# A change to a kernel

A Trainium2 kernel in raw Bass. Each change is traced through the code before it is run; then its result is given, and at the end why.

## The inputs

From the reference program:

~~~python
kernel_name = 'mk_adaln_d1_jaxref_r8_b1b5b4'
~~~

The reference program's inputs, by name, type and shape:

~~~text
L0_attn_x: float32 [4, 1024, 128]
L0_attn_ln_gamma: float32 [128]
L0_attn_ln_beta: float32 [128]
L0_attn_W_in: float32 [512, 128]
L0_attn_conv_w: float32 [256, 1, 4]
L0_attn_conv_b: float32 [256]
L0_attn_W_out: float32 [128, 256]
L0_attn_A: float32 [16, 16]
L0_attn_Bm: float32 [16, 256]
L0_attn_Cm: float32 [16, 256]
L0_ffn_router_w1: float32 [128, 128]
L0_ffn_router_w2: float32 [128, 16]
L0_ffn_w1: float32 [16, 128, 256]
L0_ffn_w2: float32 [16, 128, 256]
L0_ffn_w3: float32 [16, 256, 128]
L0_c: float32 [4, 128]
L0_wmod: float32 [128, 768]
~~~

## The kernel

This version passes the check below. Parts that the changes do not touch are left out, as marked.

~~~python
from contextlib import ExitStack
import concourse.bass as bass
from concourse import mybir
F32 = mybir.dt.float32
BF16 = mybir.dt.bfloat16
U32 = mybir.dt.uint32
I32 = mybir.dt.int32
ALU = mybir.AluOpType
ACT = mybir.ActivationFunctionType
P = 128
STEPS = 8
LN_EPS = 1e-5
CAPACITY = 32
CONV_TAPS = 4
LOWEST = -3.4028234e38
class Order:
    def __init__(self, eng, sem):
        self.eng, self.sem, self.at = eng, sem, 0
    def after(self, ins):
        self.at += 1
        ins.then_inc(self.sem, 1)
        self.eng.wait_ge(self.sem, self.at)
def adaln_block(nc, x, vectors, w_mod, w_in_t, w_in_x, w_out_t, a_pair, c_m, b_m_t, router_w1,
                router_w2, w1, w2, w3, out):
    B, L, D = x.shape
    CH = L // STEPS
    INNER = w_in_t.shape[1] // 2
    M = INNER // P
    S = a_pair.shape[0]
    E, _, DFF = w1.shape
    FH = DFF // P
    G = 4
    NG = E // G
    HALF = STEPS // 2
    W = HALF * CH
    UNITS = 2 * B
    FFN_BUFS = 3
    SLOTS = 8
    PAD = (STEPS - 1) * S
    assert CH == P and D == P and M == 2 and STEPS * S == P and G * CAPACITY == P and W == 512
    assert B == 4 and CH == 2 * STEPS * STEPS and E <= 32
    x_rows = x.rearrange("b (c j) d -> b c (j d)", j=STEPS)
    out_rows = out.rearrange("b (c j) d -> b c (j d)", j=STEPS)
    norm_rows = nc.dram_tensor("norm_rows", [B * L, D], F32, kind="Internal").ap()
    norm_by_chunk = norm_rows.rearrange("(b c j) d -> b c (j d)", b=B, j=STEPS)
    with ExitStack() as ctx:
        def sb(name, shape, dt=F32):
            return ctx.enter_context(nc.sbuf_tensor(name, shape, dt))
        def sem(name):
            return ctx.enter_context(nc.semaphore(name))
        bank = [ctx.enter_context(nc.psum_tensor(f"bank{i}", [P, W], F32)) for i in range(8)]
# ... lines 52 to 60 left out
        conv_w = vec[:, 8:16]
# ... lines 62 to 89 left out
        carry1 = sb("carry1", [S, B, CH])
        xs = sb("xs", [P, B, STEPS, D])
        hs = sb("hs", [P, B, STEPS, D])
        xhat = sb("xhat", [P, STEPS, D])
        xn = sb("xn", [P, STEPS, D])
        xn_t = sb("xn_t", [P, 2, STEPS, CH])
        u = sb("u", [P, M, STEPS, CH + 1])
        conv = sb("conv", [P, M, B, STEPS * CH])
        gate_z = sb("gate_z", [P, M, B, STEPS * CH])
        y = sb("y", [P, 2, M, W])
        early = y[:, :, :, :].rearrange("p a m t -> p (a m t)")
        wmod = early[:, 0:6 * D]
        cond_rows = early[:, 6 * D:(6 + B) * D].rearrange("p (b t) -> p b t", b=B)
# ... lines 103 to 107 left out
        routed = xs
        st1 = sb("st1", [P, STEPS, 6])
        st2 = sb("st2", [P, STEPS, 6])
        mean_var = sb("mean_var", [P, STEPS, 2])
        neg_mean = sb("neg_mean", [P, 3, B, STEPS])
        neg_shift = sb("neg_shift", [P, 3, B, STEPS])
        var = sb("var", [P, 3, B, STEPS])
        rstd = sb("rstd", [P, 3, B, STEPS])
        CH2 = CH // 2
        logits = sb("logits", [P, CH2, STEPS])
        left = xn[:, 0:HALF, :].rearrange("p j d -> p (j d)")
        exps = xhat[:, 0:HALF, :].rearrange("p j d -> p (j d)")
        found = sb("found", [P, 2 * CAPACITY])
        found_at = sb("found_at", [P, CAPACITY], U32)
        neg_max = sb("neg_max", [P, 2])
        half_max = sb("half_max", [P, 2])
        half_sum = sb("half_sum", [P, 2])
# ... lines 125 to 137 left out
        def over(base, at, dt, *shape):
            n = 1
            for d in shape:
                n *= d
            flat = base[:, :, :, :].rearrange("p m b t -> p (m b t)")
            size = 2 if dt == BF16 else 4
            ap = flat[:, at // 4:(at + n * size) // 4]
            ap = ap if dt == F32 else ap.bitcast(dt)
            names = "abcdef"[:len(shape)]
            return ap.rearrange(f"p ({' '.join(names)}) -> p {' '.join(names)}",
                                **dict(zip(names[1:], shape[1:]))), at + n * size
# ... lines 149 to 151 left out
        silu_g, at = over(gate_z, at, F32, FFN_BUFS, FH * P)
        hidden = xn_t[:, 1].rearrange("p (q f) t -> p q f t", q=G)
        value, at = over(gate_z, at, F32, B, D)
        rest, at = over(gate_z, at, F32, B, D)
        parts, at = over(gate_z, at, BF16, NG, 3, B, D)
        in_x = [sem(f"in_x{b}") for b in range(B)]
        in_vec, in_wmod, in_win, in_winx, in_wout, in_a, in_bm = (
            sem(n) for n in ("in_vec", "in_wmod", "in_win", "in_winx", "in_wout", "in_a", "in_bm"))
        in_c, in_r1, in_r2 = sem("in_c"), sem("in_r1"), sem("in_r2")
        in_expert = [sem(f"in_expert{i}") for i in range(SLOTS)]
        const_ready = sem("const_ready")
        pool_order, dve_order, act_order = sem("pool_order"), sem("dve_order"), sem("act_order")
        ones_ready = sem("ones_ready")
# ... lines 165 to 183 left out
        sc_mm, sc_read, y_ready = sem("sc_mm"), sem("sc_read"), sem("y_ready")
        out_mm, x1_ready = sem("out_mm"), sem("x1_ready")
        xhat3_ready, stored = sem("xhat3_ready"), [sem("stored0"), sem("stored1")]
        tr3_done, h2_ready, router_mm, routed_ready = (
            sem("tr3_done"), sem("h2_ready"), sem("router_mm"), sem("routed_ready"))
        logits_mm, logits_ready = sem("logits_mm"), sem("logits_ready")
        found_ready, other_mm, merged = sem("found_ready"), sem("other_mm"), sem("merged")
        max_ready, exp_ready, top_ready, weights_ready = (
            sem("max_ready"), sem("exp_ready"), sem("top_ready"), sem("weights_ready"))
        slots_mm, slots_ready = sem("slots_mm"), sem("slots_ready")
        picked_in = [sem(f"picked_in{g}") for g in range(NG)]
        ptr_done, pickt_ready = sem("ptr_done"), sem("pickt_ready")
        ffn_mm, silu_g_ready, hidden_ready = sem("ffn_mm"), sem("silu_g_ready"), sem("hidden_ready")
# ... lines 197 to 206 left out
        logit_bank, other_bank = bank[5], bank[6]
# ... lines 208 to 211 left out
        H_READY = [[1, None]] + [[2 * b, 2 * b + 1] for b in range(1, B)]
        POW = (0, 5, 8)
        block = ctx.enter_context(nc.Block())
        @block.sync
        def _(sp):
            sp.dma_start(vec[:, :], vectors).then_inc(in_vec, 16)
            sp.dma_start(xs[:, 0], x_rows[0]).then_inc(in_x[0], 16)
            sp.dma_start(wmod[:, :], w_mod).then_inc(in_wmod, 16)
            sp.dma_start(apair[:, :, :], a_pair).then_inc(in_a, 16)
            sp.dma_start(win_t[:, :], w_in_t).then_inc(in_win, 16)
            sp.dma_start(xs[:, 1], x_rows[1]).then_inc(in_x[1], 16)
            sp.dma_start(bm_t[:, :, :], b_m_t).then_inc(in_bm, 16)
            sp.dma_start(win_x[:, :, :], w_in_x).then_inc(in_winx, 16)
            for b in range(2, B):
                sp.dma_start(xs[:, b], x_rows[b]).then_inc(in_x[b], 16)
            sp.dma_start(wout_t[:, :, :], w_out_t).then_inc(in_wout, 16)
            sp.dma_start(r1[:, :], router_w1).then_inc(in_r1, 16)
            sp.wait_ge(const_ready, 4)
            for j in range(STEPS):
                sp.dma_start(c_block[S * j:S * (j + 1), j, :], c_m).then_inc(in_c, 16)
            sp.dma_start(r2[:, 0, 0:E], router_w2).then_inc(in_r2, 16)
            sp.dma_start(r2[:, 1, E:2 * E], router_w2).then_inc(in_r2, 16)
            def load_expert(e):
                s = e % SLOTS
                sp.dma_start(experts[:, s, 0:DFF], w1[e]).then_inc(in_expert[s], 16)
                sp.dma_start(experts[:, s, DFF:2 * DFF], w2[e]).then_inc(in_expert[s], 16)
                sp.dma_start(experts[:, s, 2 * DFF:].rearrange("p (f d) -> p f d", f=FH), w3[e]).then_inc(
                    in_expert[s], 16)
            for e in range(SLOTS):
                load_expert(e)
            for n in range(UNITS):
                b, hf = n // 2, n % 2
                sp.wait_ge(xhat3_ready, n + 1)
                sp.dma_start(norm_by_chunk[b][:, hf * W:(hf + 1) * W],
                             xhat3[:, hf].rearrange("p j d -> p (j d)")).then_inc(stored[hf], 16)
            for e in range(SLOTS, E):
                if e % G == 0:
                    sp.wait_ge(eout_mm, (e - SLOTS) // G + 1)
                load_expert(e)
            for n in range(UNITS):
                b, hf = n // 2, n % 2
                sp.wait_ge(final_ready, n + 1)
                sp.dma_start(out_rows[b][:, hf * W:(hf + 1) * W],
                             hs[:, b, hf * HALF:(hf + 1) * HALF, :].rearrange("p j d -> p (j d)")
                             ).then_inc(out_stored, 16)
            sp.wait_ge(out_stored, 16 * UNITS)
        @block.gpsimd
        def _(pool):
            order = Order(pool, pool_order)
            order.after(pool.memset(ident[:, :], 0.0))
            pool.affine_select(out=ident[:, :], in_=ident[:, :], compare_op=ALU.not_equal, fill=1.0, base=0,
                               pattern=[[-1, P]], channel_multiplier=1).then_inc(const_ready, 1)
            pool.memset(minus_half[:, :], -0.5).then_inc(const_ready, 1)
            def power(kind, b, j0, n, count=None):
                if count is not None:
                    pool.wait_ge(var_ready, count)
                r = rstd[:, kind, b, j0:j0 + n]
                ins = pool.tensor_tensor(r, var[:, kind, b, j0:j0 + n], minus_half[:, 0:n], ALU.pow)
                if kind != 1:
                    order.after(ins)
                    ins = pool.tensor_tensor(neg_shift[:, kind, b, j0:j0 + n], neg_mean[:, kind, b, j0:j0 + n], r,
                                             ALU.mult)
                ins.then_inc(rstd_ready, 1)
            pool.memset(r2[:, :, :], 0.0).then_inc(const_ready, 1)
            pool.memset(c_block[:, :, :], 0.0).then_inc(const_ready, 1)
            pool.wait_ge(const_ready, 2)
            power(0, 0, 0, STEPS, 1)
            pool.memset(into_pad[:, 0:PAD], 0.0).then_inc(const_ready, 1)
            pool.memset(last_pad[:, :, 0:PAD], 0.0).then_inc(const_ready, 1)
            order.after(pool.memset(select_last[:, :], 0.0))
            pool.affine_select(out=select_last[:, :], in_=select_last[:, :], compare_op=ALU.not_equal,
                               fill=1.0, base=PAD, pattern=[[-1, P]], channel_multiplier=1
                               ).then_inc(const_ready, 1)
            pool.memset(u[:, :, :, 0:1], 0.0).then_inc(const_ready, 1)
            pool.memset(carry2[:, :, 0:1], 0.0).then_inc(const_ready, 1)
            pool.memset(carry1[:, :, 0:1], 0.0).then_inc(const_ready, 1)
            def per_row(table, b, n):
                return table[:, b, 0:D].unsqueeze(1).to_broadcast([P, n, D])
            def modulated(b):
                pool.wait_ge(mod_ready, b + 1)
                for hf in range(1 if b == 0 else 2):
                    pool.wait_ge(xhat_ready, 2 * b + hf + 1)
                    tiles = slice(hf * HALF, (hf + 1) * HALF)
                    order.after(pool.tensor_tensor(hs[:, b, tiles], xhat[:, tiles, :], per_row(scale_a, b, HALF),
                                                   ALU.mult))
                    pool.tensor_tensor(hs[:, b, tiles], hs[:, b, tiles], per_row(shift_a, b, HALF), ALU.add
                                       ).then_inc(h_ready, 1)
            def base(b):
                pool.wait_ge(xn_ready, 2 * (b + 1))
                pool.wait_ge(gates_ready, 1)
                order.after(pool.tensor_tensor(hs[:, b], hs[:, b], per_row(gates, b, STEPS), ALU.mult))
                pool.tensor_tensor(hs[:, b], hs[:, b], xs[:, b], ALU.add).then_inc(base_ready, 1)
            modulated(0)
            power(0, 1, 0, STEPS, VAR1[1])
# ... lines 306 to 346 left out
        def _(act):
            def norm(kind, dst, src, b, j0, n, ready):
                act.wait_ge(rstd_ready, ready)
                for j in range(n):
                    ins = act.activation(dst(j), src(j), ACT.Identity, scale=rstd[:, kind, b, j0 + j:j0 + j + 1],
                                         bias=neg_shift[:, kind, b, j0 + j:j0 + j + 1])
                return ins
            def first_norm(b, hf):
                if b == 1 and hf == 1:
                    act.wait_ge(h0_ready, 1)
                elif b > 0:
                    act.wait_ge(h_ready, H_READY[b - 1][hf])
                norm(0, lambda j: xhat[:, hf * HALF + j, :], lambda j: xs[:, b, hf * HALF + j, :], b, hf * HALF,
                     HALF, VAR1[b]).then_inc(xhat_ready, 1)
            def transposed(b):
                for hf in range(2):
                    act.wait_ge(tr_done, 2 * b + hf + 1)
                    if b > 1:
                        act.wait_ge(xz_mm, 8 * (b - 1))
                    act.activation(xn_t[:, b % 2, hf * HALF:(hf + 1) * HALF, :], tr_bank[hf][:, :],
                                   ACT.Identity, scale=gamma, bias=beta).then_inc(xnt_ready, 1)
            def silu_conv(b, m):
                act.wait_ge(conv_done, 2 * b + m + 1)
                act.activation(conv[:, m, b], conv[:, m, b], ACT.Silu).then_inc(silu_done, 1)
            def power_step(r, k):
                n = 1 << k
                act.wait_ge(pow_mm, POW[r] + k + 1)
                ins = act.activation(powers[:, r, (n + 1) * S:(2 * n + 1) * S], small_bank[0:S, 0:n * S], ACT.Copy)
                if n == 4 and r < 2:
                    act.activation(powers[:, r + 1, S:2 * S], small_bank[0:S, 3 * S:4 * S], ACT.Copy)
                    ins = act.activation(plain[:, r + 1, 0, :], small_bank[0:S, 4 * S:5 * S], ACT.Copy)
                elif n < 4:
                    ins = act.activation(plain[:, r, k + 1, :], small_bank[0:S, n * S:(n + 1) * S], ACT.Copy)
                ins.then_inc(pow_ready, 1)
# ... lines 381 to 392 left out
            act.activation(mod_b[:, 1, :], small_bank[:, B:2 * B], ACT.Identity, bias=1.0
                           ).then_inc(mod_ready, 1)
            act.wait_ge(const_ready, 1)
            act.wait_ge(in_a, 16)
            for r in range(3):
                act.activation(powers[:, r, 0:S], ident[0:S, 0:S], ACT.Copy)
            act.activation(powers[:, 0, S:2 * S], apair[:, 1, :], ACT.Copy)
            act.activation(plain[:, 0, 0, :], apair[:, 0, :], ACT.Copy).then_inc(pow_ready, 1)
            for k in range(3):
                power_step(0, k)
            first_norm(1, 0)
            first_norm(1, 1)
            act.wait_ge(pow_mm, 4)
            act.activation(bin_w[:, :], small_bank[0:S, 0:D], ACT.Copy).then_inc(pow_ready, 1)
            act.wait_ge(pow_mm, 5)
            act.activation(into_pad[:, PAD:], small_bank[:, 0:P], ACT.Copy).then_inc(pow_ready, 1)
            transposed(0)
            for b in range(B):
                n = 8 * b
                for m in range(M):
                    for hf in range(2):
                        n += 1
                        act.wait_ge(xz_mm, n)
                        if b == 0:
                            act.wait_ge(const_ready, 8)
                        else:
                            act.wait_ge(conv_done, 2 * (b - 1) + m + 1)
                        src = xz_bank[(n - 1) % 4]
                        act.activation(u[:, m, hf * HALF:(hf + 1) * HALF, 1:],
                                       src[:, :].rearrange("p (j c) -> p j c", c=CH), ACT.Copy)
                        act.activation(conv[:, m, b, hf * W:(hf + 1) * W], src[:, :], ACT.Identity,
                                       scale=conv_w[:, CONV_TAPS * (m + 1) - 1:CONV_TAPS * (m + 1)],
                                       bias=conv_b[:, m:m + 1]).then_inc(xz_read, 1)
                        if b in (1, 2) and m + hf == 1:
                            power_step(b, m)
                    if b + 2 < B:
                        first_norm(b + 2, m)
                for k in range(2 * M):
# ... lines 431 to 437 left out
                    if b == 2 and k == 2:
                        act.wait_ge(pow_mm, 12)
                        act.activation(last_pad[:, 0, PAD:], small_bank[:, 0:P], ACT.Copy)
                        act.activation(last_pad[:, 1, PAD:], small_bank[:, P:2 * P], ACT.Copy).then_inc(pow_ready, 1)
                    if b + 1 < B and k == 1:
                        transposed(b + 1)
# ... lines 444 to 448 left out
            def third_norm(k):
                b, hf = k // 2, k % 2
                if k >= 2:
                    act.wait_ge(tr3_done, k - 1)
                    act.wait_ge(stored[hf], 16 * (k // 2))
                norm(2, lambda j: xhat3[:, hf, j, :], lambda j: hs[:, b, hf * HALF + j, :], b, hf * HALF, HALF,
                     2 * B + k + 1).then_inc(xhat3_ready, 1)
            def second_modulation(k):
                b, hf = k // 2, k % 2
                act.wait_ge(tr3_done, k + 1)
                if k >= 2:
                    act.wait_ge(router_mm, k - 1)
                act.activation(h2_t[:, hf, :], tr3_bank[hf][:, :], ACT.Identity, scale=mod_b[:, 1, b:b + 1],
                               bias=mod_b[:, 0, b:b + 1]).then_inc(h2_ready, 1)
            def router_silu(k):
                b, hf = k // 2, k % 2
                act.wait_ge(router_mm, k + 1)
                act.wait_ge(base_ready, B)
                act.activation(routed[:, b, hf * HALF:(hf + 1) * HALF, :],
                               router_bank[hf][:, :].rearrange("p (j c) -> p j c", c=CH), ACT.Silu
                               ).then_inc(routed_ready, 1)
# ... lines 470 to 478 left out
            router_silu(UNITS - 3)
            third_norm(UNITS - 1)
            second_modulation(UNITS - 1)
            router_silu(UNITS - 2)
            router_silu(UNITS - 1)
            act.wait_ge(max_ready, 1)
            act.activation(exps, logits[:, :, :].rearrange("p c j -> p (c j)"), ACT.Exp, bias=neg_max[:, 0:1],
                           accum_out=half_sum[:, 0:1]).then_inc(exp_ready, 1)
            act.wait_ge(max_ready, 2)
            act.activation(e_top[:, :], best[:, :], ACT.Exp, bias=neg_max[:, 1:2], accum_out=exp_top[:, 0:1])
            act.activation(half_part[:, :], half_max[:, :], ACT.Exp, bias=neg_max[:, 1:2]).then_inc(exp_ready, 1)
            def chosen_norm(g):
                act.wait_ge(ptr_done, g + 1)
                if g >= 2:
                    act.wait_ge(ffn_mm, G * (g - 1))
                for b in range(B):
                    ins = act.activation(picked_t[:, g % 2, :, b, :],
                                         ptr_bank[:, b * P:(b + 1) * P].rearrange("p (q c) -> p q c", q=G),
                                         ACT.Identity, scale=mod_b[:, 1, b:b + 1], bias=mod_b[:, 0, b:b + 1])
                ins.then_inc(pickt_ready, 1)
            def part(g, i):
                if i == 0:
                    act.wait_ge(value_ready, g + 1)
                    act.activation(parts[:, g, 0], value, ACT.Copy).then_inc(hi_ready, 1)
                elif i == 1:
                    act.wait_ge(rest_ready, 2 * g + 1)
                    act.activation(parts[:, g, 1], rest, ACT.Copy).then_inc(mid_ready, 1)
                else:
                    act.wait_ge(rest_ready, 2 * g + 2)
                    act.activation(parts[:, g, 2], rest, ACT.Copy).then_inc(lo_ready, 1)
            chosen_norm(0)
            for e in range(E):
# ... lines 511 to 526 left out
        def _(pe):
# ... lines 528 to 536 left out
            def power_product(r, k):
                tb, n = powers[:, r, :], 1 << k
                pe.wait_ge(pow_ready, POW[r] + k + 1)
                pe.matmul(small_bank[0:S, 0:n * S], plain[:, r, k, :], tb[:, S:(n + 1) * S], start=True, stop=True)
                pe.matmul(small_bank[0:S, n * S:(n + 1) * S], tb[:, n * S:(n + 1) * S], plain[:, r, k, :],
                          start=True, stop=True).then_inc(pow_mm, 1)
# ... lines 543 to 591 left out
            for b in range(B):
# ... lines 593 to 601 left out
                def take_bank(n):
                    if n >= 4:
                        pe.wait_ge(xz_read, n - 3)
                    elif n == 0:
                        pe.wait_ge(raw_ready, B)
                    return xz_bank[n % 4]
                def x_part(m, hf):
                    pe.wait_ge(xnt_ready, 2 * b + hf + 1)
                    pe.matmul(take_bank(n)[:, :], win_t[:, m * P:(m + 1) * P],
                              xn_t[:, b % 2, hf * HALF:(hf + 1) * HALF, :], start=True, stop=True
                              ).then_inc(xz_mm, 1)
# ... lines 613 to 632 left out
                for k in range(2 * M):
# ... lines 634 to 640 left out
                    if b == 2 and k == 2:
                        pe.wait_ge(pow_ready, 12)
                        pe.wait_ge(const_ready, 7)
                        for r in (1, 2):
                            ins = pe.matmul(small_bank[:, (r - 1) * P:r * P], select_last[:, :],
# ... lines 646 to 651 left out
            pe.wait_ge(in_c, 16 * STEPS)
            pe.wait_ge(xz_read, 8 * B - 2)
            def logits_of(batches):
                for h in range(2):
                    for b in batches:
                        ins = pe.matmul(logit_bank[32 * b:32 * b + 32, :], r2[:, h, :],
                                        routed[:, b, :, h * (CH // 2):(h + 1) * (CH // 2)], start=(h == 0),
                                        stop=(h == 1))
                return ins
            def normalised(k):
                pe.wait_ge(xhat3_ready, k + 1)
                if k >= 2:
                    pe.wait_ge(h2_ready, k - 1)
                for j in range(HALF):
                    ins = pe.transpose(tr3_bank[k % 2][:, j * P:(j + 1) * P], xhat3[:, k % 2, j, :], ident[:, :])
                ins.then_inc(tr3_done, 1)
            def router(k):
                pe.wait_ge(h2_ready, k + 1)
                pe.wait_ge(in_r1, 16)
                if k >= 2:
                    pe.wait_ge(routed_ready, k - 1)
                pe.matmul(router_bank[k % 2][:, :], r1[:, :], h2_t[:, k % 2, :], start=True, stop=True
                          ).then_inc(router_mm, 1)
# ... lines 675 to 730 left out
            def pick_transposes(g):
                pe.wait_ge(picked_in[g], 16 * B)
                if g >= 1:
                    pe.wait_ge(pickt_ready, g)
                for b in range(B):
                    ins = pe.transpose(ptr_bank[:, b * P:(b + 1) * P], picked[:, g, b, :], ident[:, :])
                ins.then_inc(ptr_done, 1)
            def expert_out(g):
                pe.wait_ge(hidden_ready, G * (g + 1))
                if g >= 1:
                    pe.wait_ge(value_ready, g)
                for b in range(B):
                    for f in range(FH):
                        for q in range(G):
                            s = (g * G + q) % SLOTS
                            w3_s = experts[:, s, 2 * DFF + f * D:2 * DFF + (f + 1) * D]
                            ins = pe.matmul(eout_bank[32 * q:32 * q + 32, b * D:(b + 1) * D],
                                            hidden[:, q, f, b * CAPACITY:(b + 1) * CAPACITY], w3_s,
                                            start=(f == 0), stop=(f == FH - 1))
                ins.then_inc(eout_mm, 1)
            def scatter(n, g):
                b, hf = n // 2, n % 2
                pe.wait_ge(onehot_ready, B * (g + 1))
                pe.wait_ge(lo_ready, g + 1)
                for k in range(HALF):
                    j = hf * HALF + k
                    for i in range(3):
                        ins = pe.matmul(scatter_bank[n][:, k * D:(k + 1) * D],
                                        onehot[:, g, b, j * CH:(j + 1) * CH], parts[:, g, i, b, :],
                                        start=(g == 0 and k == 0 and i == 0),
                                        stop=(g == NG - 1 and k == HALF - 1 and i == 2))
                return ins
            EARLY, AHEAD = 3, 5
            pick_transposes(0)
            for e in range(E):
# ... lines 766 to 773 left out
                    for f in range(FH):
                        at = half * DFF + f * P
                        ins = pe.matmul(ffn_bank[e % FFN_BUFS][:, (half * FH + f) * P:(half * FH + f + 1) * P],
                                        experts[:, s, at:at + P], picked_t[:, g % 2, q], start=True,
                                        stop=True)
                ins.then_inc(ffn_mm, 1)
                if q == 0 and g >= 1:
                    expert_out(g - 1)
                if q == 1 and g + 1 < NG:
                    pick_transposes(g + 1)
                if q == G - 1 and g >= 2:
                    for n in range(EARLY):
                        scatter(n, g - 2)
            expert_out(NG - 1)
            for n in range(AHEAD):
                if n == EARLY:
# ... lines 790 to 792 left out
            for n in range(AHEAD):
                scatter(n, NG - 1).then_inc(scatter_mm, 1)
            pe.wait_ge(value_ready, NG)
            for n in range(AHEAD, UNITS):
                for g in range(NG):
                    ins = scatter(n, g)
                ins.then_inc(scatter_mm, 1)
        @block.vector
        def _(dve):
            order = Order(dve, dve_order)
            dve.memset(ones[:, :], 1.0).then_inc(ones_ready, 1)
            def ln_stats(kind, src, stats, b, j0, n):
                for j in range(n):
                    if kind == 1 and j % HALF == 0:
                        if b == 0 and j == HALF:
                            dve.wait_ge(h0_ready, 1)
                        else:
                            dve.wait_ge(h_ready, H_READY[b][j // HALF])
                    ins = dve.bn_stats(stats[:, j, :], src(j))
                order.after(ins)
                for j in range(n):
                    ins = dve.bn_aggr(mean_var[:, j, :], stats[:, j, :])
                order.after(ins)
                dve.tensor_scalar(neg_mean[:, kind, b, j0:j0 + n], mean_var[:, 0:n, 0], -1.0, None, ALU.mult)
                dve.tensor_scalar(var[:, kind, b, j0:j0 + n], mean_var[:, 0:n, 1], LN_EPS, None, ALU.add
                                  ).then_inc(var_ready, 1)
            def second_norm(b):
                dve.wait_ge(rstd_ready, VAR2[b])
                if b > 0:
                    dve.wait_ge(tr_done, 2 * b)
                for j in range(STEPS):
                    ins = dve.tensor_scalar(xn[:, j, :], hs[:, b, j, :], neg_mean[:, 1, b, j:j + 1],
                                            rstd[:, 1, b, j:j + 1], ALU.add, ALU.mult)
                    if j % HALF == HALF - 1:
                        ins.then_inc(xn_ready, 1)
            def stats_a(b):
                dve.wait_ge(in_x[b], 16)
                ln_stats(0, lambda j: xs[:, b, j, :], st1, b, 0, STEPS)
            def conv_tap(b, m, s):
                if s == 1:
                    dve.wait_ge(xz_read, 8 * b + 2 * m + 2)
                else:
                    dve.wait_ge(tap_done, 2 * (2 * b + m) + s - 1)
                acc = conv[:, m, b].rearrange("p (j c) -> p j c", c=CH)
                w = conv_w[:, CONV_TAPS * (m + 1) - 1 - s:CONV_TAPS * (m + 1) - s]
                dve.scalar_tensor_tensor(out=acc[:, s:, :], in0=u[:, m, 0:STEPS - s, 1:], scalar=w,
                                         in1=acc[:, s:, :], op0=ALU.mult, op1=ALU.add)
                dve.scalar_tensor_tensor(out=acc[:, 0:s, :], in0=u[:, m, STEPS - s:, 0:CH], scalar=w,
                                         in1=acc[:, 0:s, :], op0=ALU.mult, op1=ALU.add
                                         ).then_inc(tap_done if s < CONV_TAPS - 1 else conv_done, 1)
            def conv_taps(b, m):
                for s in range(1, CONV_TAPS):
                    conv_tap(b, m, s)
            dve.wait_ge(ones_ready, 1)
            dve.wait_ge(cond_ready, 1)
# ... lines 848 to 871 left out
            def hold_gate(which, place):
                raw = gates[:, :, which * D:(which + 1) * D]
                sign, size = place[:, 0], place[:, 1]
                if which == 0:
                    dve.wait_ge(raw_ready, B)
                order.after(dve.tensor_scalar(sign, raw, 0.0, 2.0, ALU.is_ge, ALU.mult))
                order.after(dve.scalar_tensor_tensor(out=size, in0=sign, scalar=-1.0, in1=raw, op0=ALU.add,
                                                     op1=ALU.mult))
                order.after(dve.tensor_scalar(size, size, 0.25, None, ALU.max))
                dve.scalar_tensor_tensor(out=raw, in0=sign, scalar=-1.0, in1=size, op0=ALU.add,
                                         op1=ALU.mult).then_inc(gates_ready, 1)
            def gated_w_out(b):
                if b == 0:
                    dve.wait_ge(in_wout, 16)
                    dve.wait_ge(gates_ready, 1)
                for m in range(M):
                    ins = dve.scalar_tensor_tensor(out=wout_g[:, b, m, :], in0=wout_t[:, m, :], scalar=0.5,
                                                   in1=gates[:, b, 0:D], op0=ALU.mult, op1=ALU.mult)
                ins.then_inc(wout_ready, 1)
            def columns(t):
                return t[:, :, :].rearrange("p b C -> p (b C)")
# ... lines 893 to 905 left out
            dve.wait_ge(scan_mm, 4)
            dve.tensor_tensor(y3[:, :, 1], y3[:, :, 1], small_bank[:, 76:76 + B], ALU.add).then_inc(scan_step, 1)
            gated_w_out(3)
            dve.wait_ge(scan_mm, 5)
            dve.wait_ge(const_ready, 10)
            dve.tensor_copy(carry2[:, :, 1:], small_bank[0:S, 128:128 + 16 * B].rearrange(
                "p (b C) -> p b C", b=B)[:, :, 1:]).then_inc(scan_step, 1)
            conv_tap(B - 1, 0, 2)
            dve.wait_ge(scan_mm, 6)
            dve.tensor_tensor(columns(y2), columns(y2), small_bank[:, 192:192 + 16 * B], ALU.add).then_inc(scan_step, 1)
            dve.wait_ge(scan_mm, 7)
            dve.tensor_copy(carry1[:, :, 1:], tr_bank[0][0:S, :].rearrange("p (b C) -> p b C", b=B)[:, :, 1:]
                            ).then_inc(scan_step, 1)
            conv_tap(B - 1, 0, 3)
            dve.wait_ge(scan_mm, 8)
            dve.tensor_tensor(columns(y1), columns(y1), tr_bank[1][:, :], ALU.add).then_inc(state_ready, 1)
            conv_taps(B - 1, 1)
            for n in range(UNITS + 1):
                if n < UNITS:
                    b, hf = n // 2, n % 2
                    cols = slice(hf * W, (hf + 1) * W)
                    dve.wait_ge(silu_done, 2 * (b + 1))
                    dve.wait_ge(xz_read, 8 * (b + 1))
                    for m in range(M):
                        dve.wait_ge(sc_mm, 2 * n + m + 1)
                        dve.tensor_tensor(conv[:, m, b, cols], conv[:, m, b, cols], sc_bank[m][:, :],
                                          ALU.add).then_inc(sc_read, 1)
                    if n >= 2:
                        dve.wait_ge(out_mm, n - 1)
                    for m in range(M):
                        dve.wait_ge(sc_read, 2 * n + m + 1)
                        dve.scalar_tensor_tensor(out=y[:, n % 2, m, :], in0=gate_z[:, m, b, cols], scalar=1.0,
                                                 in1=conv[:, m, b, cols], op0=ALU.add, op1=ALU.mult
                                                 ).then_inc(y_ready, 1)
                if 1 <= n <= UNITS:
                    k1 = n - 1
                    b, hf = k1 // 2, k1 % 2
                    dve.wait_ge(out_mm, k1 + 1)
                    dve.wait_ge(base_ready, b + 1)
                    rows = hs[:, b, hf * HALF:(hf + 1) * HALF, :].rearrange("p j d -> p (j d)")
                    dve.tensor_tensor(rows, rows, out_bank[:, :], ALU.add).then_inc(x1_ready, 1)
                    dve.wait_ge(x1_ready, k1 + 1)
                    if k1 >= 2:
# ... lines 949 to 955 left out
            dve.wait_ge(out_mm, UNITS)
            hold_gate(1, gate_b_parts)
            dve.wait_ge(const_ready, 13)
            order.after(dve.tensor_scalar(lane[:, :], lane[:, :], E, None, ALU.bitwise_and))
            order.after(dve.tensor_scalar(half_start[:, :], lane[:, :], float(L // 2 // E), None, ALU.mult))
            dve.wait_ge(logits_mm, 1)
            order.after(dve.tensor_copy(logits[:, :, :].rearrange("p c j -> p j c"),
                                        logit_bank[:, :].rearrange("p (j c) -> p j c", c=CH // 2)))
            flat = logits[:, :, :].rearrange("p c j -> p (c j)")
            for r in range(CAPACITY // 8):
                src = flat if r == 0 else left
                eight = found[:, 8 * r:8 * r + 8]
                order.after(dve.max(eight, src))
                if r == 0:
                    dve.tensor_scalar(neg_max[:, 0:1], found[:, 0:1], -1.0, None, ALU.mult).then_inc(max_ready, 1)
                ins = dve.max_index(found_at[:, 8 * r:8 * r + 8], eight, src)
                if r + 1 < CAPACITY // 8:
                    ins = dve.match_replace(left, eight, src, LOWEST)
                order.after(ins)
            dve.tensor_scalar(found[:, CAPACITY:], found_at[:, :], half_start[:, 0:1], None, ALU.add
                              ).then_inc(found_ready, 1)
            dve.wait_ge(other_mm, 1)
            other = other_bank[:, CAPACITY - 1::-1]
            other_token = other_bank[:, 2 * CAPACITY - 1:CAPACITY - 1:-1]
            dve.tensor_tensor(keep[:, :], found[:, 0:CAPACITY], other, ALU.is_ge)
            dve.tensor_tensor(best[:, :], found[:, 0:CAPACITY], other, ALU.max)
            order.after(dve.tensor_tensor(best_token[:, :], found[:, CAPACITY:], other_token, ALU.subtract))
            order.after(dve.tensor_tensor(best_token[:, :], best_token[:, :], keep[:, :], ALU.mult))
            dve.tensor_tensor(best_token[:, :], best_token[:, :], other_token, ALU.add).then_inc(weights_ready, 1)
            dve.tensor_copy(half_max[:, 0:1], found[:, 0:1])
            order.after(dve.tensor_copy(half_max[:, 1:2], other_bank[:, 0:1]))
            merged_at = dve.tensor_tensor(neg_max[:, 1:2], half_max[:, 0:1], half_max[:, 1:2], ALU.max)
            merged_at.then_inc(merged, 1)
            dve.wait_ge(slots_mm, 1)
            dve.wait_ge(const_ready, 12)
            dve.tensor_tensor(slot_row[:, :], slot_bank[0][:, 0:NG * B], batch_row[:, :, :].rearrange("p g b -> p (g b)"),
                              ALU.add).then_inc(slots_ready, 1)
            dve.tensor_copy(slot_at[:, 0, :], slot_bank[0][:, 0:NG * B])
            dve.wait_ge(merged, 1)
            dve.tensor_scalar(neg_max[:, 1:2], neg_max[:, 1:2], -1.0, None, ALU.mult).then_inc(max_ready, 1)
            dve.wait_ge(other_mm, 2)
            order.after(dve.tensor_copy(half_sum[:, 1:2], other_bank[:, 2 * CAPACITY:2 * CAPACITY + 1]))
# ... lines 998 to 1008 left out
            def one_hot(t):
                dve.tensor_scalar(onehot[:, t // B, t % B, :], token_of[:, :, :].rearrange("p j c -> p (j c)"),
                                  slot_at[:, 0, t:t + 1], None, ALU.is_equal).then_inc(onehot_ready, 1)
            def expert_value(g):
                dve.wait_ge(eout_mm, g + 1)
                if g >= 1:
                    dve.wait_ge(lo_ready, g)
                else:
                    dve.wait_ge(gates_ready, 2)
                for b in range(B):
                    ins = dve.scalar_tensor_tensor(out=value[:, b, :], in0=eout_bank[:, b * D:(b + 1) * D],
                                                   scalar=slot_at[:, 1, g * B + b:g * B + b + 1],
                                                   in1=gates[:, b, D:2 * D], op0=ALU.mult, op1=ALU.mult)
                ins.then_inc(value_ready, 1)
            for t in range((NG - 1) * B):
                one_hot(t)
            for e in range(E):
                g, q = e // G, e % G
                if g == 0:
                    one_hot((NG - 1) * B + q)
                dve.wait_ge(silu_g_ready, e + 1)
                if e >= G and q == 0:
                    dve.wait_ge(eout_mm, g)
                dve.tensor_tensor(hidden[:, q].rearrange("p f t -> p (f t)"), silu_g[:, e % FFN_BUFS, :],
                                  ffn_bank[e % FFN_BUFS][:, FH * P:2 * FH * P], ALU.mult).then_inc(hidden_ready, 1)
                if g >= 1 and q == 1:
                    expert_value(g - 1)
            expert_value(NG - 1)
            for n in range(UNITS):
                b, hf = n // 2, n % 2
                dve.wait_ge(scatter_mm, n + 1)
                rows = hs[:, b, hf * HALF:(hf + 1) * HALF, :].rearrange("p j d -> p (j d)")
                dve.tensor_tensor(rows, rows, scatter_bank[n][:, :], ALU.add).then_inc(final_ready, 1)
def kernel(**inputs):
    import numpy as np
# ... lines 1044 to 1067 left out
    args = {n: nc.dram_tensor(f"in_{n}", v.shape, mybir.dt.from_np(v.dtype), kind="ExternalInput").ap()
            for n, v in arrays.items()}
    out = nc.dram_tensor("out_0", arrays["x"].shape, F32, kind="ExternalOutput").ap()
# ... lines 1071 to 1074 left out
~~~

## The check

Each version is built for the chip and then run in the instruction-level simulator with its race detector on. The run must end, and the outputs must be finite and agree with the reference within bounds. A version can fail by a data race, a semaphore race, a deadlock, NaN or inf, wrong values, a read of memory that it has not written, or a refusal by the build. The simulator fills memory that was never written with NaN and refuses most reads of bytes that still belong to an earlier tile. The race detector takes semaphore waits and drains, with what follows from them, as order. Queue order serves between TensorE's matmuls and transposes, except in the row-tile case below; on another engine it does not order a compute instruction's write after an earlier compute instruction's read, whatever the distance. It also counts as data races, when nothing orders them, two engines on one PSUM bank and 32-partition quadrant, reads included; two matmuls from different row tiles of one tiling mode into one bank and quadrant; and two Pool instructions in which different Q7 cores both read or both write the same 16 partitions, the cores being counted from each operand's start partition. A wait on an engine's compute instruction covers its earlier compute instructions. Most reads of SBUF or PSUM bytes last written under another tensor's name are refused, padding included.

## Change 1, to the kernel above

~~~diff
--- before.py
+++ after.py
@@ -93,7 +93,8 @@
         xhat = sb("xhat", [P, STEPS, D])
         xn = sb("xn", [P, STEPS, D])
         xn_t = sb("xn_t", [P, 2, STEPS, CH])
-        u = sb("u", [P, M, STEPS, CH + 1])
+        HALO = CONV_TAPS - 1
+        u = sb("u", [P, M, HALO + STEPS, CH])
         conv = sb("conv", [P, M, B, STEPS * CH])
         gate_z = sb("gate_z", [P, M, B, STEPS * CH])
         y = sb("y", [P, 2, M, W])
@@ -114,8 +115,7 @@
         var = sb("var", [P, 3, B, STEPS])
         rstd = sb("rstd", [P, 3, B, STEPS])
         CH2 = CH // 2
-        logits = sb("logits", [P, CH2, STEPS])
-        left = xn[:, 0:HALF, :].rearrange("p j d -> p (j d)")
+        left = [xn[:, k * HALF:(k + 1) * HALF, :].rearrange("p j d -> p (j d)") for k in range(2)]
         exps = xhat[:, 0:HALF, :].rearrange("p j d -> p (j d)")
         found = sb("found", [P, 2 * CAPACITY])
         found_at = sb("found_at", [P, CAPACITY], U32)
@@ -155,6 +155,7 @@
         rest, at = over(gate_z, at, F32, B, D)
         parts, at = over(gate_z, at, BF16, NG, 3, B, D)
         in_x = [sem(f"in_x{b}") for b in range(B)]
+        in_x0_rest = sem("in_x0_rest")
         in_vec, in_wmod, in_win, in_winx, in_wout, in_a, in_bm = (
             sem(n) for n in ("in_vec", "in_wmod", "in_win", "in_winx", "in_wout", "in_a", "in_bm"))
         in_c, in_r1, in_r2 = sem("in_c"), sem("in_r1"), sem("in_r2")
@@ -187,6 +188,7 @@
         tr3_done, h2_ready, router_mm, routed_ready = (
             sem("tr3_done"), sem("h2_ready"), sem("router_mm"), sem("routed_ready"))
         logits_mm, logits_ready = sem("logits_mm"), sem("logits_ready")
+        left_ready, index_ready = sem("left_ready"), sem("index_ready")
         found_ready, other_mm, merged = sem("found_ready"), sem("other_mm"), sem("merged")
         max_ready, exp_ready, top_ready, weights_ready = (
             sem("max_ready"), sem("exp_ready"), sem("top_ready"), sem("weights_ready"))
@@ -215,7 +217,9 @@
         @block.sync
         def _(sp):
             sp.dma_start(vec[:, :], vectors).then_inc(in_vec, 16)
-            sp.dma_start(xs[:, 0], x_rows[0]).then_inc(in_x[0], 16)
+            for hf in range(2):
+                sp.dma_start(xs[:, 0, hf * HALF:(hf + 1) * HALF].rearrange("p j d -> p (j d)"),
+                             x_rows[0][:, hf * W:(hf + 1) * W]).then_inc(in_x[0] if hf == 0 else in_x0_rest, 16)
             sp.dma_start(wmod[:, :], w_mod).then_inc(in_wmod, 16)
             sp.dma_start(apair[:, :, :], a_pair).then_inc(in_a, 16)
             sp.dma_start(win_t[:, :], w_in_t).then_inc(in_win, 16)
@@ -282,7 +286,7 @@
             pool.affine_select(out=select_last[:, :], in_=select_last[:, :], compare_op=ALU.not_equal,
                                fill=1.0, base=PAD, pattern=[[-1, P]], channel_multiplier=1
                                ).then_inc(const_ready, 1)
-            pool.memset(u[:, :, :, 0:1], 0.0).then_inc(const_ready, 1)
+            pool.memset(u[:, :, 0:HALO, 0:1], 0.0).then_inc(const_ready, 1)
             pool.memset(carry2[:, :, 0:1], 0.0).then_inc(const_ready, 1)
             pool.memset(carry1[:, :, 0:1], 0.0).then_inc(const_ready, 1)
             def per_row(table, b, n):
@@ -418,8 +422,10 @@
                         else:
                             act.wait_ge(conv_done, 2 * (b - 1) + m + 1)
                         src = xz_bank[(n - 1) % 4]
-                        act.activation(u[:, m, hf * HALF:(hf + 1) * HALF, 1:],
-                                       src[:, :].rearrange("p (j c) -> p j c", c=CH), ACT.Copy)
+                        tiles = src[:, :].rearrange("p (j c) -> p j c", c=CH)
+                        act.activation(u[:, m, HALO + hf * HALF:HALO + (hf + 1) * HALF, :], tiles, ACT.Copy)
+                        if hf == 1:
+                            act.activation(u[:, m, 0:HALO, 1:], tiles[:, HALF - HALO:, 0:CH - 1], ACT.Copy)
                         act.activation(conv[:, m, b, hf * W:(hf + 1) * W], src[:, :], ACT.Identity,
                                        scale=conv_w[:, CONV_TAPS * (m + 1) - 1:CONV_TAPS * (m + 1)],
                                        bias=conv_b[:, m:m + 1]).then_inc(xz_read, 1)
@@ -482,7 +488,8 @@
             router_silu(UNITS - 2)
             router_silu(UNITS - 1)
             act.wait_ge(max_ready, 1)
-            act.activation(exps, logits[:, :, :].rearrange("p c j -> p (c j)"), ACT.Exp, bias=neg_max[:, 0:1],
+            act.wait_ge(index_ready, 1)
+            act.activation(exps, logit_bank[:, :], ACT.Exp, bias=neg_max[:, 0:1],
                            accum_out=half_sum[:, 0:1]).then_inc(exp_ready, 1)
             act.wait_ge(max_ready, 2)
             act.activation(e_top[:, :], best[:, :], ACT.Exp, bias=neg_max[:, 1:2], accum_out=exp_top[:, 0:1])
@@ -655,8 +662,8 @@
                 for h in range(2):
                     for b in batches:
                         ins = pe.matmul(logit_bank[32 * b:32 * b + 32, :], r2[:, h, :],
-                                        routed[:, b, :, h * (CH // 2):(h + 1) * (CH // 2)], start=(h == 0),
-                                        stop=(h == 1))
+                                        routed[:, b, :, h * (CH // 2):(h + 1) * (CH // 2)].rearrange("p j c -> p c j"),
+                                        start=(h == 0), stop=(h == 1))
                 return ins
             def normalised(k):
                 pe.wait_ge(xhat3_ready, k + 1)
@@ -777,10 +784,11 @@
                                         experts[:, s, at:at + P], picked_t[:, g % 2, q], start=True,
                                         stop=True)
                 ins.then_inc(ffn_mm, 1)
-                if q == 0 and g >= 1:
-                    expert_out(g - 1)
-                if q == 1 and g + 1 < NG:
-                    pick_transposes(g + 1)
+                if q == 1:
+                    if g >= 1:
+                        expert_out(g - 1)
+                    if g + 1 < NG:
+                        pick_transposes(g + 1)
                 if q == G - 1 and g >= 2:
                     for n in range(EARLY):
                         scatter(n, g - 2)
@@ -803,6 +811,8 @@
             dve.memset(ones[:, :], 1.0).then_inc(ones_ready, 1)
             def ln_stats(kind, src, stats, b, j0, n):
                 for j in range(n):
+                    if kind == 0 and b == 0 and j % HALF == 0:
+                        dve.wait_ge(in_x[0] if j == 0 else in_x0_rest, 16)
                     if kind == 1 and j % HALF == 0:
                         if b == 0 and j == HALF:
                             dve.wait_ge(h0_ready, 1)
@@ -826,7 +836,8 @@
                     if j % HALF == HALF - 1:
                         ins.then_inc(xn_ready, 1)
             def stats_a(b):
-                dve.wait_ge(in_x[b], 16)
+                if b > 0:
+                    dve.wait_ge(in_x[b], 16)
                 ln_stats(0, lambda j: xs[:, b, j, :], st1, b, 0, STEPS)
             def conv_tap(b, m, s):
                 if s == 1:
@@ -834,11 +845,9 @@
                 else:
                     dve.wait_ge(tap_done, 2 * (2 * b + m) + s - 1)
                 acc = conv[:, m, b].rearrange("p (j c) -> p j c", c=CH)
-                w = conv_w[:, CONV_TAPS * (m + 1) - 1 - s:CONV_TAPS * (m + 1) - s]
-                dve.scalar_tensor_tensor(out=acc[:, s:, :], in0=u[:, m, 0:STEPS - s, 1:], scalar=w,
-                                         in1=acc[:, s:, :], op0=ALU.mult, op1=ALU.add)
-                dve.scalar_tensor_tensor(out=acc[:, 0:s, :], in0=u[:, m, STEPS - s:, 0:CH], scalar=w,
-                                         in1=acc[:, 0:s, :], op0=ALU.mult, op1=ALU.add
+                dve.scalar_tensor_tensor(out=acc, in0=u[:, m, HALO - s:HALO - s + STEPS, :],
+                                         scalar=conv_w[:, CONV_TAPS * (m + 1) - 1 - s:CONV_TAPS * (m + 1) - s],
+                                         in1=acc, op0=ALU.mult, op1=ALU.add
                                          ).then_inc(tap_done if s < CONV_TAPS - 1 else conv_done, 1)
             def conv_taps(b, m):
                 for s in range(1, CONV_TAPS):
@@ -919,7 +928,8 @@
             conv_tap(B - 1, 0, 3)
             dve.wait_ge(scan_mm, 8)
             dve.tensor_tensor(columns(y1), columns(y1), tr_bank[1][:, :], ALU.add).then_inc(state_ready, 1)
-            conv_taps(B - 1, 1)
+            conv_tap(B - 1, 1, 1)
+            conv_tap(B - 1, 1, 2)
             for n in range(UNITS + 1):
                 if n < UNITS:
                     b, hf = n // 2, n % 2
@@ -937,6 +947,8 @@
                         dve.scalar_tensor_tensor(out=y[:, n % 2, m, :], in0=gate_z[:, m, b, cols], scalar=1.0,
                                                  in1=conv[:, m, b, cols], op0=ALU.add, op1=ALU.mult
                                                  ).then_inc(y_ready, 1)
+                    if n == 0:
+                        conv_tap(B - 1, 1, 3)
                 if 1 <= n <= UNITS:
                     k1 = n - 1
                     b, hf = k1 // 2, k1 % 2
@@ -959,19 +971,19 @@
             order.after(dve.tensor_scalar(lane[:, :], lane[:, :], E, None, ALU.bitwise_and))
             order.after(dve.tensor_scalar(half_start[:, :], lane[:, :], float(L // 2 // E), None, ALU.mult))
             dve.wait_ge(logits_mm, 1)
-            order.after(dve.tensor_copy(logits[:, :, :].rearrange("p c j -> p j c"),
-                                        logit_bank[:, :].rearrange("p (j c) -> p j c", c=CH // 2)))
-            flat = logits[:, :, :].rearrange("p c j -> p (c j)")
-            for r in range(CAPACITY // 8):
-                src = flat if r == 0 else left
+            rounds = CAPACITY // 8
+            for r in range(rounds):
+                src = logit_bank[:, :] if r == 0 else left[(r - 1) % 2]
                 eight = found[:, 8 * r:8 * r + 8]
+                if r > 0:
+                    dve.wait_ge(left_ready, r)
                 order.after(dve.max(eight, src))
                 if r == 0:
                     dve.tensor_scalar(neg_max[:, 0:1], found[:, 0:1], -1.0, None, ALU.mult).then_inc(max_ready, 1)
-                ins = dve.max_index(found_at[:, 8 * r:8 * r + 8], eight, src)
-                if r + 1 < CAPACITY // 8:
-                    ins = dve.match_replace(left, eight, src, LOWEST)
-                order.after(ins)
+                if r + 1 < rounds:
+                    dve.match_replace(left[r % 2], eight, src, LOWEST).then_inc(left_ready, 1)
+                dve.max_index(found_at[:, 8 * r:8 * r + 8], eight, src).then_inc(index_ready, 1)
+            dve.wait_ge(index_ready, rounds)
             dve.tensor_scalar(found[:, CAPACITY:], found_at[:, :], half_start[:, 0:1], None, ALU.add
                               ).then_inc(found_ready, 1)
             dve.wait_ge(other_mm, 1)
@@ -1031,7 +1043,7 @@
                     dve.wait_ge(eout_mm, g)
                 dve.tensor_tensor(hidden[:, q].rearrange("p f t -> p (f t)"), silu_g[:, e % FFN_BUFS, :],
                                   ffn_bank[e % FFN_BUFS][:, FH * P:2 * FH * P], ALU.mult).then_inc(hidden_ready, 1)
-                if g >= 1 and q == 1:
+                if g >= 1 and q == 2:
                     expert_value(g - 1)
             expert_value(NG - 1)
             for n in range(UNITS):
~~~

### Trace

1. Hunks in order.
- `u` goes from `[P, M, STEPS, CH+1]` to `[P, M, HALO+STEPS, CH]`, with HALO = 3.
- `logits` is removed and `left` becomes two halves of `xn`.
- New semaphores are `in_x0_rest`, `left_ready` and `index_ready`.
- The load of `xs[:, 0]` is split in two DMAs.
- The Pool memset of `u` now covers `[:, :, 0:3, 0:1]`.
- ACT writes `u` at offset HALO and adds a halo copy.
- The Exp reads `logit_bank` directly.
- The moving operand of the logits matmul is rearranged to `p c j`.
- `expert_out` moves from q 0 to q 1 on PE.
- `ln_stats` and `stats_a` change their input waits.
- `conv_tap` becomes one instruction.
- `conv_tap(B-1, 1, 3)` moves into the n = 0 trip.
- The top-k rounds ping-pong.
- `expert_value` moves from q 1 to q 2.

2. Does `u` still give the same convolution? The old tap s took tile j-s for j >= s, and for j < s it took tile STEPS-s+j one column earlier. The new slice starts at HALO-s.
- For s = 1, slots 2..9: slot 2 is halo 2, and slots 3..9 are tiles 0..6.
- For s = 3, slots 0..7 are halo 0..2, then tiles 0..4.
- The halo copy is `tiles[:, HALF - HALO:, 0:CH - 1]` at hf = 1. Local tiles 1..3 are global 5, 6, 7, stored in columns 1..127. For s = 3 and j = 0, tile 5 = STEPS-3 is wanted and halo 0 holds it.

The values agree.

3. Who writes every byte of `u`? Column 0 of the three halo slots comes from the Pool memset. The const_ready order is ident 1, minus_half 2, r2 3, c_block 4, into_pad 5, last_pad 6, select_last 7, `u` 8, and ACT waits for 8. Main slots 3..6 come from hf 0 and 7..10 from hf 1. Batch b > 0 rewrites `u[:, m]` only after `conv_done` 2(b-1)+m+1, the last tap of batch b-1 on that m. The halo copy sits between ACT's other two reads of the same bank, and `xz_read` on the later activation covers it. Tap 1 waits for 8b+2m+2, which includes hf 1. All reads are covered.

4. Is the merged tap safe in place? Output and `in1` are the same pattern, `acc`, `[P, 8, 128]`, and `in0` has that shape, all in SBUF from partition 0. Taps 2 and 3 wait for `tap_done` at 2(2b+m)+s-1. For b = 3, m = 1 these are 15 and 16, and each earlier (b, m) gives two increments. The counts are met.

5. Space: `u` grows from 2064 to 2816 words, 3008 bytes per partition, and `logits` gives back 2048. Net growth is 960 bytes. The total cannot be formed from the printed lines.

6. Split load: the halves fill `xs[:, 0, 0:4]` and `xs[:, 0, 4:8]` from columns 0..511 and 512..1023, one semaphore each, each counting 16. `ln_stats` waits for the first at j = 0 and for `in_x0_rest` at j = 4. ACT's `first_norm` follows through `var_ready`, Pool's pow and `rstd_ready`; Pool's `base` follows through `xn_ready`. No printed reader relies on `in_x[0]` alone for the second half.

7. The logits layout: `routed[:, b, :, h*64:...]` is `[P, 8, 64]`, rearranged to `[P, 64, 8]`, steps 1 and 128, 512 columns. The partition dimension stays first, and the output is one 2 KiB bank row. The bank now holds c-major, j-minor order, exactly what the removed copy built. Index c*8+j is unchanged.

8. Vector instructions on the bank: `max`, `match_replace` and `max_index` read PSUM with `eight` in SBUF. The Trainium skill's PSUM page limits a VectorE instruction to one PSUM tensor input and exempts the match-load pairs; here there is only one PSUM input anyway. All outputs go to SBUF.

9. Rounds by hand.
- r = 0: max on the bank, waited; `match_replace` to left[0], left_ready 1; `max_index`, index_ready 1.
- r = 1: waits left_ready 1, max on left[0], replace into left[1], then `max_index` reads left[0].
- r = 2: replace writes left[0]. Could the r = 1 `max_index` still be reading? Between them stands `order.after(dve.max(eight, src))`, whose wait covers earlier Vector instructions, that `max_index` included.
- r = 3: waits left_ready 3 and reads left[0], with no replace.

Then `dve.wait_ge(index_ready, rounds)` waits for 4 before `found_at` is read. Ordered throughout.

10. left[1] overwrites `xn[:, 4:8]`, which PE transposed earlier. DVE has waited for `out_mm` at UNITS, later PE work than the transposes. The bytes keep the name `xn`.

11. Do ACT and DVE meet on bank 5? DVE's bank reads are the r = 0 max, replace and index; the index is last. ACT's `act.wait_ge(index_ready, 1)` follows them, and later rounds use SBUF. PE's next write to bank 5 depends on left-out lines. The printed `other_bank` is bank 6, so the transfer of `found` does not touch it. `half_sum` reaches DVE through `other_mm` 2, which has to come after the Exp.

12. Delayed tap: the n = 0 trip needs `silu_done` 2, `xz_read` 8 and `sc_mm` 1 and 2. It touches `conv` of batch 0 and none of batch 3. `silu_conv(3, 1)` needs `conv_done` 8, now after n = 0; batch 3's result is first read at n = 6, which waits for `silu_done` 8. PE's visible precondition is `xz_read` 30. The ACT order around lines 431-448 is left out; no cycle shows.

13. Moved `expert_out`. For g = 1, DVE at e = 4 waits for `eout_mm` 1 before overwriting `hidden[:, 0]`. PE first issues e = 4 and e = 5, then `expert_out(0)` needing `hidden_ready` 4, already reached by e = 3. FFN e = 5 takes `ffn_bank[2]`, last consumed at e = 2, whose hidden is done. So PE gets to `expert_out(0)`. A middle trip, g = 2, repeats this with e = 9 and `hidden_ready` 8. SP's reloads wait for `eout_mm` 1, reached during group 1, before group 2 needs them.

14. Moved `expert_value`: at g = 1 it runs after hidden e = 6, needing `silu_g_ready` 7. Could ACT wait for `value_ready` 1 before silu 6? That would close a cycle: if `part(0, 0)` ran by the q = 1 trip, ACT would stop there while DVE needed the later silu. The calls of `part` lie in left-out lines 511-526, so this stays an open risk, not a finding. PE's next `expert_out` wants `value_ready` 1 at group 2, q = 1, which is later. `eout_bank` and `value` keep their waits, `value_ready` g and `lo_ready` g.

15. No printed line yields a fault. The riskiest new access is ACT's direct read of `logit_bank`, closed against DVE by `act.wait_ge(index_ready, 1)`; the replace into left[0] is closed by the wait on the r = 2 max. The remaining doubt is a deadlock through ACT's unseen `part` placement. The forecast is that this version passes.

Verdict before the run: it passes the check (chance of passing: 73 in 100).

### Result

The version passed the check.

## Why change 1 passed

A near version failed with a semaphore race:

~~~text
SemaphoreRace: DVE (I-2092) waits for semaphore $100 in_x0 >= 16, which can be met by SP (I-53) (incremented it to 16) and also by SP (I-54) (incremented it to 32): on hardware the wait may pass after either.
~~~

From that version to this one:

~~~diff
--- before.py
+++ after.py
@@ -156,4 +156,5 @@
         parts, at = over(gate_z, at, BF16, NG, 3, B, D)
         in_x = [sem(f"in_x{b}") for b in range(B)]
+        in_x0_rest = sem("in_x0_rest")
         in_vec, in_wmod, in_win, in_winx, in_wout, in_a, in_bm = (
             sem(n) for n in ("in_vec", "in_wmod", "in_win", "in_winx", "in_wout", "in_a", "in_bm"))
@@ -219,5 +220,5 @@
             for hf in range(2):
                 sp.dma_start(xs[:, 0, hf * HALF:(hf + 1) * HALF].rearrange("p j d -> p (j d)"),
-                             x_rows[0][:, hf * W:(hf + 1) * W]).then_inc(in_x[0], 16)
+                             x_rows[0][:, hf * W:(hf + 1) * W]).then_inc(in_x[0] if hf == 0 else in_x0_rest, 16)
             sp.dma_start(wmod[:, :], w_mod).then_inc(in_wmod, 16)
             sp.dma_start(apair[:, :, :], a_pair).then_inc(in_a, 16)
@@ -812,5 +813,5 @@
                 for j in range(n):
                     if kind == 0 and b == 0 and j % HALF == 0:
-                        dve.wait_ge(in_x[0], 16 * (j // HALF + 1))
+                        dve.wait_ge(in_x[0] if j == 0 else in_x0_rest, 16)
                     if kind == 1 and j % HALF == 0:
                         if b == 0 and j == HALF:
~~~

The easiest place to break was the split load of `xs[:, 0]`. Two DMAs now fill it, and `ln_stats` wants to start on the first half before the second has landed. The line that keeps it right is `.then_inc(in_x[0] if hf == 0 else in_x0_rest, 16)`, paired with `dve.wait_ge(in_x[0] if j == 0 else in_x0_rest, 16)`: each half has its own semaphore, so 16 can only mean that half's DMA.

The near version put both increments on `in_x[0]` and waited for `16 * (j // HALF + 1)`, that is 16 at j = 0 and 32 at j = 4. The message names that first wait: `in_x0 >= 16` can be met by SP I-53 (to 16) or SP I-54 (to 32).

The rule is in the message and in the Trainium skill's DMA page: DMAs in flight together finish their engine shares independently, so on a shared semaphore a count of 16 can mix shares of both, and the page asks for one semaphore per in-flight slot. On a chip the near version could read stale rows of the first half (not run).

The trace in hindsight. The forecast was right. Step 6 decided it: one semaphore per half, each counting 16, waited at j = 0 and at j = 4. It did not say why a shared count would fail. Step 13 is right that FFN e = 5 takes `ffn_bank[2]`, since `FFN_BUFS = 3`; it leaves out e = 4, which takes `ffn_bank[1]`, last used at e = 1, and the conclusion stands. The pass settles the space total of step 5, in the build, and, for the simulator only, the doubt of step 14, which rested on the unseen `part` calls, and the unseen bank 5 and ACT order of steps 11 and 12.

To carry over. When one load is split into several DMAs so that a consumer can start on the first piece, check that each piece has its own semaphore, or that a later piece's increment is ordered after the wait or after the increments that the wait counts; otherwise a wait for 16 on a shared one can be met by either DMA.
